# Gated cross-attention followed by a top-two mixture-of-experts feed-forward

A Trainium2 kernel in raw Bass, and a series of changes to it. Each change is traced through the code, then its result is given.

`attention_phase` runs sixteen batch iterations with four head groups each. The tensor engine projects keys and values and forms scores. The scalar engine copies PSUM and takes exponentials. The vector engine does maxima, normalisation and gating, and the pool engine lays out queries and moves rows. Each of these four engines runs its own program with a first, a mid and a last kind of iteration; semaphore thresholds computed from the batch index `b` order the engines, and `par` selects one of two key, value and mask buffers. `expert_phase` then walks `E * ROUNDS` units of 512 slots, skipping inactive ones by a table, with weights and hidden tiles in rings and each operand split into a high and a low part. Finally it gathers each token's two expert rows, weights them, adds the residual and stores the output, with a separate branch for tied gate logits.

## The inputs

The reference program's inputs, by name, type and shape:

~~~text
x: float32 [16, 100, 512]
ctx_1024: float32 [16, 722, 512]
mask_Bx1x1xS2_bf0: bool [16, 1, 1, 722]
g_xattn: float32 [1]
g_ffn: float32 [1]
L0_xattn_W_q: float32 [512, 512]
L0_xattn_b_q: float32 [512]
L0_xattn_W_k: float32 [512, 512]
L0_xattn_b_k: float32 [512]
L0_xattn_W_v: float32 [512, 512]
L0_xattn_b_v: float32 [512]
L0_xattn_W_o: float32 [512, 512]
L0_xattn_b_o: float32 [512]
L0_ffn_W1: float32 [8, 512, 2048]
L0_ffn_b1: float32 [8, 2048]
L0_ffn_W2: float32 [8, 2048, 512]
L0_ffn_b2: float32 [8, 512]
L0_ffn_Wr: float32 [512, 8]
L0_ffn_br: float32 [8]
~~~

## The kernel

This version passes the check below. Parts that the changes do not touch are left out, as marked.

~~~python
from contextlib import ExitStack
import concourse.bass as bass
from concourse import mybir
B, LQ, D = 16, 100, 512
S = 722
H, DK = 16, 32
E, HID = 8, 2048
EPS = 1e-5
SCALE = float(DK) ** -0.5
P = 128
DC = D // P
KT = 122
NT = 6
SP_ = KT * NT
HALF = SP_ // 2
HT = NT // 2
REAL = (HALF, S - HALF)
GH = P // DK
NG = H // GH
NQ = GH * LQ
UK = DC
UH = UK + HT
SLOTS = 512
ROUNDS = 4
ROWS = SLOTS * ROUNDS
NS = SLOTS // P
NJ = HID // P
RAW = 4
RING = 4
MASKED = -3.0e38
OOB = float(1 << 20)
ALU = mybir.AluOpType
ACT = mybir.ActivationFunctionType
AX = mybir.AxisListType
# ... lines 35 to 39 left out
T_PRO = ["xT", "Q", "QT", "bc3"]
T_0 = ["xT", "bc0", "Q", "bc1", "QT", "bc2", "bc3"]
T_MID = ["op", "xT", "bc0", "Q", "rT", "bc1", "rm", "QT", "bc2", "pos", "bc3"]
T_LAST = ["op", "bc0", "rT", "bc1", "rm", "bc2", "pos"]
T_EPI = ["op", "rT", "rm", "pos"]
def t_index(b, kind, name):
    if kind == "pro":
        return T_PRO.index(name)
    if kind == "first":
        return len(T_PRO) + T_0.index(name)
    if kind == "epi":
        return len(T_PRO) + len(T_0) + (B - 2) * len(T_MID) + len(T_LAST) + T_EPI.index(name)
    order = T_MID if kind == "mid" else T_LAST
    return len(T_PRO) + len(T_0) - len(T_MID) + len(T_MID) * b + order.index(name)
def f32(ap):
    return ap.bitcast(F32)
# ... lines 56 to 59 left out
def alone(eng, passed):
    eng.sem_inc(passed, 1)
class Chain:
    def __init__(self, eng, sem, base, passed=None):
        self.eng, self.sem, self.base, self.n, self.passed = eng, sem, base, 0, passed
    def then(self, ins):
        ins.then_inc(self.sem, 1)
        self.n += 1
    def link(self, ins):
        self.then(ins)
        self.eng.wait_ge(self.sem, self.base + self.n)
        if self.passed is not None:
            alone(self.eng, self.passed)
def attention_phase(nc, A):
    with ExitStack() as ctx:
        def sb(name, shape, dt=F32):
            return ctx.enter_context(nc.sbuf_tensor(name, shape, dt))
        def sem(name):
            return ctx.enter_context(nc.semaphore(name))
# ... lines 79 to 140 left out
        pa = [ctx.enter_context(nc.psum_tensor(f"pa{i}", [P, 512], F32)) for i in range(2)]
        psc = [ctx.enter_context(nc.psum_tensor(f"psc{i}", [P, 512], F32)) for i in range(2)]
        pm = ctx.enter_context(nc.psum_tensor("pm", [P, 2, 512], F32))
        po = ctx.enter_context(nc.psum_tensor("po", [P, 512], F32))
        pt = ctx.enter_context(nc.psum_tensor("pt", [P, 512], F32))
# ... lines 146 to 160 left out
        NCONST = 17
# ... lines 162 to 164 left out
        def _(sp):
# ... lines 166 to 179 left out
            def load_mask(b):
                wait(sp, m_used, b)
                alone(sp, A["passed"])
                sp.dma_start(mrow8[:, :], A["mrow"][bass.ds(b, 1), :].rearrange("b s -> (b s)")
                             .partition_broadcast(LQ)).then_inc(m_in, 16)
            def load_res(b):
                wait(sp, x1_out, 16 * b)
                alone(sp, A["passed"])
                wait(sp, ln2_step, N_LN2 * b)
                alone(sp, A["passed"])
                sp.dma_start(x1[:, :], A["x"][bass.ds(b, 1)].rearrange("b l d -> (b l) d")).then_inc(xres_in, 16)
# ... lines 191 to 204 left out
            for dst, src in ((ident, A["ident"]), (tri, A["tri"]), (blockm, A["blockm"]), (rankc, A["rankc"]),
                             (rankv, A["rankv"]), (rowbase, A["rowbase"]), (bq, A["bq"]), (bk, A["bk"]), (bv, A["bv"]),
                             (wr, A["wr"]), (mkey8, A["mkey"]), (thr32, A["thr32"]), (unit32, A["unit32"])):
                sp.dma_start(dst[:], src).then_inc(const_in, 16)
            sp.dma_start(br[:, :], A["br"].partition_broadcast(LQ)).then_inc(const_in, 16)
            sp.dma_start(gbo[:, :], A["bo"].partition_broadcast(LQ)).then_inc(const_in, 16)
            sp.dma_start(gx[:, 0:1], A["gx"].partition_broadcast(P)).then_inc(const_in, 16)
            sp.dma_start(gx[:, 1:2], A["gf"].partition_broadcast(P)).then_inc(const_in, 16)
            load_x(0)
            load_mask(0)
# ... lines 215 to 228 left out
            def bank(k):
                return pa[(UH * half + k) % 2]
            def unit(k):
                if k == 0:
                    wait(pe, v_copy, HT * hh - 1)
                elif k == 1:
                    wait(pe, v_copy, HT * hh)
                elif k < UK + 2:
                    wait(pe, k_lo, UK * hh + k - 1)
                else:
                    wait(pe, v_copy, HT * hh + k - UK - 1)
                if k == 0:
                    wait(pe, c_lo, hh + 1)
                if k < UK:
                    o = bank(k)[:, 0:HALF]
                    n = 0
                    for c in range(DC):
                        wh, wl = wkh[:, c, k * P:(k + 1) * P], wkl[:, c, k * P:(k + 1) * P]
                        for w, x in ((wh, ch[half]), (wh, cl[half]), (wl, ch[half])):
                            last = pe.matmul(o, w, x[:, c, :], start=(n == 0), stop=(n == 3 * DC - 1))
                            n += 1
                else:
                    t = k - UK
                    o = bank(k)[0:KT, 0:D]
                    n = 0
                    for c in range(DC):
                        xh, xl = ch[half][:, c, t * KT:(t + 1) * KT], cl[half][:, c, t * KT:(t + 1) * KT]
                        for x, w in ((xh, wvh), (xl, wvh), (xh, wvl)):
                            last = pe.matmul(o, x, w[:, c, :], start=(n == 0), stop=(n == 3 * DC - 1))
                            n += 1
                last.then_inc(proj_ready, 1)
            return unit
        @block.tensor
        def _(pe):
# ... lines 263 to 299 left out
            def q_transposes(b, kind, nxt):
# ... lines 301 to 304 left out
                last.then_inc(t_ready, 1)
            def max_head(G, kpar, c, h, nxt=None):
                if h == 0:
                    wait(pe, qb_hi, G + 1)
# ... lines 309 to 315 left out
            def broadcast_shift(b, kind, name, G):
                wait(pe, diag_ready, G + 1)
                t_use(b, kind, name)
                pe.matmul(pt[:, 0:NQ], onesr[:, :], diag[:, :, :].rearrange("p h q -> p (h q)"),
                          start=True, stop=True).then_inc(t_ready, 1)
            def scores(G, par, c):
                wait(pe, qb_ready, G + 1)
                q_h = qbh[:, :, :].rearrange("p h q -> p (h q)")
                q_l = qbl[:, :, :].rearrange("p h q -> p (h q)")
                for t in range(NT):
# ... lines 326 to 329 left out
                    pe.matmul(o, k_h, q_l, start=False, stop=False)
                    pe.matmul(o, k_l, q_h, start=False, stop=True).then_inc(s_ready, 1)
            def weigh_values(b, G, par, c):
                if c == 0:
# ... lines 334 to 348 left out
            def out_product(b, kind, prev):
                wait(pe, norm_step, N_NORM * NG * (prev + 1))
                t_use(b, kind, "op")
                for c in range(DC):
                    last = pe.matmul(pt[0:LQ, 0:D], ot[:, c, :], wo[:, c, :], start=(c == 0), stop=(c == DC - 1))
                last.then_inc(t_ready, 1)
            def gate_transposes(b, kind, prev):
                wait(pe, ln2_step, N_LN2 * (prev + 1))
                t_use(b, kind, "rT")
                for c in range(DC):
# ... lines 359 to 366 left out
            def positions(b, kind, prev):
                wait(pe, gate_step, N_GATE * prev + 3)
                t_use(b, kind, "pos")
                pe.matmul(pt[0:LQ, 0:E], tri[:, :], sel[:, :], start=True, stop=True)
                pe.matmul(pt[0:LQ, E:2 * E], ones[0:LQ, 0:LQ], sel[:, :], start=True, stop=True).then_inc(t_ready, 1)
            def iteration(b, kind, par):
                more, prev = kind != "last", kind != "first"
                for g in range(NG):
                    G = NG * b + g
                    scores(G, par, g)
                    if g == 0 and prev:
                        out_product(b, kind, b - 1)
                    unit = pe_units(pe, b + 1, g // 2) if more else None
                    ks = list(range(UK)) if g % 2 == 0 else list(range(UK, UH))
                    for i in range(GH):
                        if more and i < len(ks):
                            unit(ks[i])
                        if g < NG - 1:
                            max_head(G + 1, par, g + 1, i)
                        elif more:
                            max_head(G + 1, 1 - par, 0, i, nxt=b + 1)
                        if i == 0:
                            if more and g == 0:
                                x_transposes(b, kind, b + 1)
                            if more and g == 1:
                                q_product(b, kind, b + 1)
                            if prev and g == 2:
                                gate_product(b, kind, b - 1)
                            if prev and g == 3:
                                positions(b, kind, b - 1)
                        if i == 1 and prev:
                            if g == 1:
                                gate_transposes(b, kind, b - 1)
                        if i == 1 and more and g == 2:
                            q_transposes(b, kind, b + 1)
                    weigh_values(b, G, par, g)
                    if g < NG - 1 or more:
                        broadcast_shift(b, kind, f"bc{g}", G + 1)
            pe.wait_ge(w_lo, 1)
            pe.wait_ge(const_in, 16 * NCONST)
            pe.wait_ge(setup_dve, 1)
            first = pe_units(pe, 0, 0)
            for k in range(UK):
# ... lines 410 to 420 left out
                second(k)
            for h in range(GH):
                max_head(0, 0, 0, h, nxt=0)
            broadcast_shift(0, "pro", "bc3", 0)
            iteration(0, "first", 0)
            pe.wait_ge(w_in[3], 16)
            with pe.Fori(0, (B - 4) // 2) as i:
                iteration(2 * i + 1, "mid", 1)
                iteration(2 * i + 2, "mid", 0)
            iteration(B - 3, "mid", 1)
            iteration(B - 2, "mid", 0)
            iteration(B - 1, "last", 1)
            out_product(B, "epi", B - 1)
            gate_transposes(B, "epi", B - 1)
            gate_product(B, "epi", B - 1)
            positions(B, "epi", B - 1)
        @block.scalar
        def _(act):
            raww = prob[:, :, :].rearrange("p t n -> p (t n)")[:, 0:DC * D]
            def split_weight(n, hi):
                act.wait_ge(w_in[n], 16)
                act.activation(hi[:, :, :].rearrange("p c n -> p (c n)"), raww, ACT.Copy).then_inc(w_hi, 1)
# ... lines 443 to 447 left out
            def unit(b, half, k, par):
                hh = 2 * b + half
                act.wait_ge(proj_ready, UH * hh + k + 1)
                src = pa[(UH * half + k) % 2]
                if k < UK:
                    wait(act, s_ready, NT * NG * (b - 1))
                    act.activation(kh[par][:, k, half * HALF:(half + 1) * HALF], src[:, 0:HALF], ACT.Identity,
                                   bias=bk[:, k:k + 1]).then_inc(k_hi, 1)
                else:
                    wait(act, pv_done, NG * (b - 1))
                    act.activation(vv[par][:, half * HT + k - UK, :], src[0:KT, 0:D], ACT.Copy).then_inc(v_copy, 1)
# ... lines 459 to 464 left out
            def gate_copy(b, kind, prev):
                act.wait_ge(t_ready, t_index(b, kind, "rT") + 1)
                act.activation(x2t[:, :, :].rearrange("p c q -> p (c q)"), pt[:, 0:DC * LQ], ACT.Copy).then_inc(x2t_ready, 1)
            def shift_copy(b, kind, name, G):
                act.wait_ge(t_ready, t_index(b, kind, name) + 1)
                wait(act, s_used, NT * G)
                act.activation(shift[:, :], pt[0:KT, 0:NQ], ACT.Copy).then_inc(shift_ready, 1)
            def exps(b, G):
                for t in range(NT):
                    act.wait_ge(s_used, NT * G + t + 1)
                    alone(act, A["passed"])
                    act.activation(prob[0:KT, t, :], prob[0:KT, t, :], ACT.Exp,
                                   bias=mkey[:, bass.ds(NT * b + t, 1)], scale=SCALE).then_inc(p_ready, 1)
            def gate_exps(prev):
                act.wait_ge(gate_step, N_GATE * prev + 3)
                act.activation(ex[:, :], lg[:, :], ACT.Exp, bias=nm1[:, :]).then_inc(gate_exp, 1)
            def iteration(b, kind, par):
                more, prev = kind != "last", kind != "first"
                for g in range(NG):
                    G = NG * b + g
                    exps(b, G)
                    ks = list(range(UK)) if g % 2 == 0 else list(range(UK, UH))
                    for i in range(GH):
                        if more and i < len(ks):
                            unit(b + 1, g // 2, ks[i], 1 - par)
                        if i == 0 and more and g == 0:
                            x_hi(b, kind, b + 1)
                        if i == 0 and more and g == 1:
                            q_copy(b, kind)
                        if i == 0 and prev and g == 3:
                            gate_exps(b - 1)
                        if i == 1 and prev and g == 1:
                            gate_copy(b, kind, b - 1)
                    if more and g == 0:
                        split_ctx(b + 1, 1)
                    if more and g == 2 and not (isinstance(b, int) and b == B - 2):
                        split_ctx(b + 2, 0)
                    if g < NG - 1 or more:
                        shift_copy(b, kind, f"bc{g}", G + 1)
# ... lines 504 to 515 left out
            q_copy(0, "pro")
            split_ctx(1, 0)
            for k in range(UH):
                unit(0, 1, k, 0)
            shift_copy(0, "pro", "bc3", 0)
            iteration(0, "first", 0)
            with act.Fori(0, (B - 4) // 2) as i:
                iteration(2 * i + 1, "mid", 1)
                iteration(2 * i + 2, "mid", 0)
            iteration(B - 3, "mid", 1)
            iteration(B - 2, "mid", 0)
            iteration(B - 1, "last", 1)
            gate_copy(B, "epi", B - 1)
            gate_exps(B - 1)
        @block.vector
        def _(dve):
# ... lines 532 to 543 left out
            def key_lo(b, half, k, par):
                hh = 2 * b + half
                dve.wait_ge(k_hi, UK * hh + k + 1)
                at = slice(half * HALF, (half + 1) * HALF)
                dve.scalar_tensor_tensor(out=kl[par][:, k, at], in0=pa[(UH * half + k) % 2][:, 0:HALF],
                                         scalar=bk[:, k:k + 1], in1=f32(kh[par][:, k, at]),
                                         op0=ALU.add, op1=ALU.subtract).then_inc(k_lo, 1)
            def head_max(G, h, mpar):
                dve.wait_ge(max_ready, GH * G + h + 1)
                alone(dve, A["passed"])
                dve.tensor_tensor_reduce(junk[:, :, :], pm[0:LQ, :, 0:HALF], mrow[mpar][:, :, :], 1.0, MASKED,
                                         ALU.add, ALU.max, mx[:, h:h + 1]).then_inc(max_used, 1)
            def diagonals(G):
                dve.wait_ge(max_used, GH * (G + 1))
                dve.tensor_tensor(diag[:, :, :], ident[0:LQ, 0:LQ].unsqueeze(1).broadcast_to([LQ, GH, LQ]),
                                  mx[:, :].unsqueeze(2).broadcast_to([LQ, GH, LQ]), ALU.mult).then_inc(diag_ready, 1)
            def normalise(G, c):
                dve.wait_ge(pv_done, G + 1)
# ... lines 562 to 570 left out
            def ln1_apply(b):
                dve.wait_ge(ln1_pow, 2 * (b + 1))
                dve.tensor_scalar(xn[:, :], xn[:, :], mv[:, 0:1], rstd[:, :], ALU.subtract, ALU.mult).then_inc(ln1_step, 1)
            def x_lo(b, kind, nxt):
                dve.wait_ge(xt_hi, nxt + 1)
# ... lines 576 to 582 left out
                                         bq[:, :].unsqueeze(2).broadcast_to([P, NG, LQ]), ALU.add)
                       )
                s.link(dve.tensor_copy(qth[:, :, :], qt[:, :, :]))
                s.link(dve.tensor_tensor(qtl[:, :, :], qt[:, :, :], f32(qth[:, :, :]), ALU.subtract))
            def mask_row(b, par):
                dve.wait_ge(m_in, 16 * (b + 1))
                dve.tensor_scalar(mrow[par][:, :, :].rearrange("p a n -> p (a n)"), mrow8[:, :], MASKED, None,
                                  ALU.mult).then_inc(m_used, 1)
                dve.wait_ge(m_used, b + 1)
            def residual(b, kind, prev):
                dve.wait_ge(t_ready, t_index(b, kind, "op") + 1)
                dve.wait_ge(xres_ready, prev + 1)
                dve.scalar_tensor_tensor(out=x1[:, :], in0=pt[0:LQ, 0:D], scalar=tg[0:LQ, 0:1], in1=x1[:, :],
                                         op0=ALU.mult, op1=ALU.add).then_inc(x1_ready, 1)
                dve.wait_ge(x1_ready, prev + 1)
                s = Chain(dve, ln2_step, N_LN2 * prev, A["passed"])
                s.link(dve.bn_stats(st2[:, :], x1[:, :]))
                s.link(dve.bn_aggr(mv2[:, :], st2[:, :]))
            def ln2_apply(prev):
                dve.wait_ge(ln2_pow, 2 * (prev + 1))
                wait(dve, xn2_out, 16 * prev)
                wait(dve, row_out, 32 * prev)
                dve.tensor_scalar(xn2[:, :], x1[:, :], mv2[:, 0:1], rs2[:, :], ALU.subtract, ALU.mult).then_inc(ln2_step, 1)
            def gate(b, kind, prev):
                dve.wait_ge(t_ready, t_index(b, kind, "rm") + 1)
                s = Chain(dve, gate_step, N_GATE * prev, A["passed"])
                s.link(dve.tensor_tensor(lg[:, :], pt[0:LQ, 0:E], br[:, :], ALU.add))
                s.link(dve.max(m8[:, :], lg[:, :]))
                dve.tensor_scalar(nm1[:, :], m8[:, 0:1], -1.0, None, ALU.mult)
                s.link(dve.tensor_scalar(sel[:, :], lg[:, :], m8[:, 1:2], None, ALU.is_ge))
            def gate_weights(prev):
                dve.wait_ge(gate_exp, prev + 1)
# ... lines 615 to 619 left out
            def slots_of(b, kind, prev):
# ... lines 621 to 634 left out
                dve.tensor_tensor(skv[:, :, :], sk[:, :, :], wgt[:, :].unsqueeze(1).broadcast_to([LQ, E, E]),
                                  ALU.mult).then_inc(idx_ready, 1)
                dve.wait_ge(idx_ready, 4 * prev + 1)
                dve.tensor_reduce(A["w_all"][:, bass.ds(E * prev, E)], skv[:, :, :], AX.X, ALU.add).then_inc(idx_ready, 1)
# ... lines 639 to 642 left out
            def iteration(b, kind, par):
                more, prev = kind != "last", kind != "first"
                for g in range(NG):
                    G = NG * b + g
# ... lines 647 to 677 left out
            split_weight(0, wkh, wkl)
            dve.memset(ones[:, :], 1.0).then_inc(setup_dve, 1)
            dve.memset(zero8[:, :], 0.0)
            dve.memset(seen[:, :], 0.0)
            dve.memset(zero32[:, :], 0.0)
            dve.wait_ge(setup_dve, 1)
            dve.tensor_copy(onesr[:, :], ones[0:LQ, :]).then_inc(setup_dve, 1)
            split_weight(1, wvh, wvl)
            dve.wait_ge(const_in, 16 * NCONST)
            dve.tensor_scalar(mkey[:, :], mkey8[:, :], MASKED, None, ALU.mult).then_inc(setup_dve, 1)
            dve.wait_ge(setup_act, 1)
            dve.tensor_scalar(gbo[:, :], gbo[:, :], tg[0:LQ, 0:1], None, ALU.mult).then_inc(setup_dve, 1)
            ln1_stats(0)
            ln1_apply(0)
            mask_row(0, 0)
            for k in range(UK):
# ... lines 694 to 700 left out
            ln1_apply(1)
            for h in range(GH):
                head_max(0, h, 0)
            diagonals(0)
            dve.wait_ge(setup_dve, 4)
            iteration(0, "first", 0)
            with dve.Fori(0, (B - 4) // 2) as i:
                iteration(2 * i + 1, "mid", 1)
                iteration(2 * i + 2, "mid", 0)
            iteration(B - 3, "mid", 1)
            iteration(B - 2, "mid", 0)
            iteration(B - 1, "last", 1)
            residual(B, "epi", B - 1)
            ln2_apply(B - 1)
            gate(B, "epi", B - 1)
            gate_weights(B - 1)
# ... lines 717 to 736 left out
        def _(pool):
            def lay_queries(G, c, nxt=None):
                if nxt is not None:
                    wait(pool, qt_step, N_QT * (nxt + 1))
                wait(pool, s_ready, NT * G)
                for dst, src, done in ((qbh, qth, qb_hi), (qbl, qtl, qb_ready)):
                    pool.tensor_tensor(dst[:, :, :], f32(src[:, c, :]).unsqueeze(1).broadcast_to([P, GH, LQ]),
                                       blockm[:, :, :], ALU.mult).then_inc(done, 1)
            def sum_tiles(G):
                pool.wait_ge(p_ready, NT * (G + 1))
# ... lines 747 to 754 left out
            def power(n, ready, want, dst, src, done):
                pool.wait_ge(ready, want)
                alone(pool, A["passed"])
                pool.tensor_scalar(dst[:, :], src[:, 1:2], EPS, None, ALU.add).then_inc(done, 1)
                pool.wait_ge(done, 2 * n + 1)
                pool.tensor_tensor(dst[:, :], dst[:, :], mhalf[:, :], ALU.pow).then_inc(done, 1)
# ... lines 761 to 763 left out
            def store_rows(b):
                pool.wait_ge(x1_ready, b + 1)
                alone(pool, A["passed"])
                pool.dma_start(A["x1_d"][bass.ds(b, 1)].rearrange("b l d -> (b l) d"), x1[:, :]).then_inc(x1_out, 16)
                pool.wait_ge(ln2_step, N_LN2 * (b + 1))
                alone(pool, A["passed"])
                pool.dma_start(A["xn2_d"][bass.ds(b, 1)].rearrange("b l d -> (b l) d"), xn2[:, :]).then_inc(xn2_out, 16)
# ... lines 771 to 777 left out
            def iteration(b, kind, par):
                more, prev = kind != "last", kind != "first"
                for g in range(NG):
                    G = NG * b + g
                    if g < NG - 1:
                        lay_queries(G + 1, g + 1)
                    elif more:
                        lay_queries(G + 1, 0, nxt=b + 1)
                    if g == 0 and prev:
                        power(b - 1, ln2_step, N_LN2 * (b - 1) + 2, rs2, mv2, ln2_pow)
                    sum_tiles(G)
                    if g == 2 and more and not (isinstance(b, int) and b == B - 2):
                        power(b + 2, ln1_step, N_LN1 * (b + 2) + 2, rstd, mv, ln1_pow)
                    if g == 1 and prev:
                        store_rows(b - 1)
                    if g == 3:
                        residual_bias(b)
                    if more and g == 0:
                        ctx_lo(b + 1, 1)
                    if more and g == 2 and not (isinstance(b, int) and b == B - 2):
                        ctx_lo(b + 2, 0)
                    if g == 3 and prev:
                        scatter(b - 1)
# ... lines 801 to 806 left out
            pool.wait_ge(const_in, 16 * NCONST)
            ctx_lo(1, 0)
            power(1, ln1_step, N_LN1 + 2, rstd, mv, ln1_pow)
            pool.wait_ge(setup_dve, 4)
            lay_queries(0, 0, nxt=0)
            iteration(0, "first", 0)
            with pool.Fori(0, (B - 4) // 2) as i:
                iteration(2 * i + 1, "mid", 1)
                iteration(2 * i + 2, "mid", 0)
            iteration(B - 3, "mid", 1)
            iteration(B - 2, "mid", 0)
            iteration(B - 1, "last", 1)
            power(B - 1, ln2_step, N_LN2 * (B - 1) + 2, rs2, mv2, ln2_pow)
            store_rows(B - 1)
            scatter(B - 1)
            pool.wait_ge(x1_out, 16 * B)
            pool.wait_ge(xn2_out, 16 * B)
            pool.wait_ge(row_out, 32 * B)
def expert_phase(nc, A):
    with ExitStack() as ctx:
        def sb(name, shape, dt=F32):
            return ctx.enter_context(nc.sbuf_tensor(name, shape, dt))
        def sem(name):
            return ctx.enter_context(nc.semaphore(name))
# ... lines 831 to 845 left out
        pix = [sb(f"pix{i}", [LQ, 2], I32) for i in range(2)]
        tix, tiw = sb("tix", [LQ, E], I32), sb("tiw", [LQ, E])
        pt = [ctx.enter_context(nc.psum_tensor(f"ptx{i}", [P, 512], F32)) for i in range(2)]
        ph = [ctx.enter_context(nc.psum_tensor(f"ph{i}", [P, 512], F32)) for i in range(2)]
        py = ctx.enter_context(nc.psum_tensor("py", [P, NS, 512], F32))
        raw_in = [sem(f"raw_in{i}") for i in range(RAW)]
        xr_in, econst_in, y_out = sem("xr_in"), sem("econst_in"), sem("y_out")
        pair_in = [sem(f"pair_in{i}") for i in range(2)]
        res_in = [sem(f"res_in{i}") for i in range(2)]
        o_out = [sem(f"o_out{i}") for i in range(2)]
        dispatched, index_ready, tie_in, tie_step = sem("dispatched"), sem("index_ready"), sem("tie_in"), sem("tie_step")
        e_hi, e_lo = sem("e_hi"), sem("e_lo")
        xt_ready, xt_copied, xt_split = sem("xt_ready"), sem("xt_copied"), sem("xt_split")
        h_ready, h_gelu, h_hi, h_lo, w2_done = sem("h_ready"), sem("h_gelu"), sem("h_hi"), sem("h_lo"), sem("w2_done")
        y_copied, pair_step, pair_done = sem("y_copied"), sem("pair_step"), sem("pair_done")
        C_LO, C_W2, C_XT, C_XS, C_GELU, C_HLO, C_YC = 2 * RAW, RING, DC, 2, 2, 2, 1
        table, w_all, i_all = A["table"], A["w_all"], A["i_all"]
        NU = E * ROUNDS
        block = ctx.enter_context(nc.Block())
        def over_units(eng, unit):
            with eng.Fori(0, E) as e:
                with eng.Fori(0, ROUNDS) as r:
                    active = eng.value_load(table[0:1, bass.ds(e * ROUNDS + r, 1)], min_val=0, max_val=1)
                    before = eng.value_load(table[0:1, bass.ds(e * ROUNDS + r + NU, 1)], min_val=0, max_val=NU)
                    with eng.If(active > 0):
                        unit(e, r, before)
        @block.sync
        def _(sp):
            sp.dma_start(ident[:, :], A["ident"]).then_inc(econst_in, 16)
            sp.dma_start(b1[:, :].rearrange("p (e j) -> p e j", e=E), A["b1"].rearrange("e p j -> p e j")).then_inc(econst_in, 16)
            sp.dma_start(b2[:, :], A["b2"].partition_broadcast(P)).then_inc(econst_in, 16)
            sp.wait_ge(dispatched, 1)
            def unit(e, r, n):
                sp.wait_ge(xt_ready, C_XT + DC * n)
                alone(sp, A["passed"])
                sp.dma_start(xr[:, :, :], A["slots"][bass.ds(e * ROWS + r * SLOTS, SLOTS), :]
                             .rearrange("(s p) d -> p s d", p=P)).then_inc(xr_in, 16)
                for q in range(NJ // 2):
                    sp.wait_ge(e_lo, C_LO + NJ * n + 2 * (q - RAW) + 2)
                    alone(sp, A["passed"])
                    for m, w in enumerate(("W1", "W2")):
                        sp.dma_start(wraw[q % RAW][:, m, :, :], A[w][bass.ds(e, 1), :, 2 * q:2 * q + 2, :]
                                     .rearrange("e p j n -> (e p) j n")).then_inc(raw_in[q % RAW], 16)
            over_units(sp, unit)
            with sp.Fori(0, B // 2) as i:
                for par in range(2):
                    sp.wait_ge(o_out[par], 16 * i)
                    alone(sp, A["passed"])
                    sp.dma_start(xo[par][:, :], A["x1_d"][bass.ds(2 * i + par, 1)].rearrange("b l d -> (b l) d")).then_inc(res_in[par], 16)
        @block.tensor
        def _(pe):
            pe.sem_inc(xt_ready, C_XT)
            pe.sem_inc(w2_done, C_W2)
            pe.wait_ge(econst_in, 48)
            def unit(e, r, n):
                pe.wait_ge(xr_in, 16 * n + 16)
                for c in range(DC):
                    pe.wait_ge(xt_split, C_XS + DC * n + c - 1)
                    for s in range(NS):
                        last = pe.transpose(pt[c % 2][:, s * P:(s + 1) * P], xr[:, s, c * P:(c + 1) * P], ident[:, :])
                    last.then_inc(xt_ready, 1)
                pe.wait_ge(xt_split, C_XS + DC * n + DC)
                def first(j):
                    pe.wait_ge(e_lo, C_LO + NJ * n + j + 1)
                    pe.wait_ge(h_gelu, C_GELU + NJ * n + j - 1)
                    k = 0
                    for c in range(DC):
                        w_h, w_l = wh[j % RING][:, 0, c * P:(c + 1) * P], wl[j % RING][:, 0, c * P:(c + 1) * P]
                        for w, x in ((w_h, xh), (w_h, xl), (w_l, xh)):
                            last = pe.matmul(ph[j % 2][:, :], w, x[:, c, :], start=(k == 0), stop=(k == 3 * DC - 1))
                            k += 1
                    last.then_inc(h_ready, 1)
                def second(j):
                    pe.wait_ge(h_lo, C_HLO + NJ * n + j + 1)
                    if j == 0:
                        pe.wait_ge(y_copied, C_YC + n)
                    a, b = j == 0, j == NJ - 1
                    for s in range(NS):
                        h_h, h_l = hh[j % RING][:, s * P:(s + 1) * P], hl[j % RING][:, s * P:(s + 1) * P]
                        pe.matmul(py[:, s, :], h_h, wh[j % RING][:, 1, :], start=a, stop=False)
                        pe.matmul(py[:, s, :], h_h, wl[j % RING][:, 1, :], start=False, stop=False)
                        last = pe.matmul(py[:, s, :], h_l, wh[j % RING][:, 1, :], start=False, stop=b)
                    last.then_inc(w2_done, 1)
                for j in range(NJ + 2):
                    if j < NJ:
                        first(j)
                    if j >= 2:
                        second(j - 2)
            over_units(pe, unit)
        @block.scalar
        def _(act):
            act.sem_inc(h_gelu, C_GELU)
            act.wait_ge(econst_in, 48)
            def unit(e, r, n):
                def high(j):
                    q = j // 2
                    act.wait_ge(raw_in[q % RAW], 64 * n + 32 * (q // RAW) + 32)
                    act.wait_ge(w2_done, C_W2 + NJ * n + j - RING + 1)
                    act.activation(wh[j % RING][:, :, :], wraw[q % RAW][:, :, j % 2, :], ACT.Copy).then_inc(e_hi, 1)
                high(0)
                high(1)
                for c in range(DC):
                    act.wait_ge(xt_ready, C_XT + DC * n + c + 1)
                    act.activation(xh[:, c, :], pt[c % 2][:, :], ACT.Copy).then_inc(xt_copied, 1)
                for j in range(NJ):
                    if j + 2 < NJ:
                        high(j + 2)
                    act.wait_ge(h_ready, NJ * n + j + 1)
                    act.wait_ge(h_lo, C_HLO + NJ * n + j - 1)
                    alone(act, A["passed"])
                    act.activation(hid[j % 2][:, :], ph[j % 2][:, :], ACT.Gelu,
                                   bias=b1[:, bass.ds(e * NJ + j, 1)]).then_inc(h_gelu, 1)
            over_units(act, unit)
            with act.Fori(0, B // 2) as i:
                for par in range(2):
                    act.wait_ge(pair_done, 2 * i + par + 1)
                    act.dma_start(A["out"][bass.ds(2 * i + par, 1)].rearrange("b l d -> (b l) d"), y1[par][:, :]).then_inc(o_out[par], 16)
            for par in range(2):
                act.wait_ge(o_out[par], 16 * (B // 2))
        @block.vector
        def _(dve):
            dve.sem_inc(xt_split, C_XS)
            dve.sem_inc(h_lo, C_HLO)
            dve.sem_inc(y_copied, C_YC)
            dve.wait_ge(econst_in, 48)
            def unit(e, r, n):
                for c in range(DC):
                    dve.wait_ge(xt_copied, DC * n + c + 1)
                    dve.tensor_tensor(xl[:, c, :], pt[c % 2][:, :], f32(xh[:, c, :]), ALU.subtract).then_inc(xt_split, 1)
                for j in range(NJ):
                    dve.wait_ge(h_gelu, C_GELU + NJ * n + j + 1)
                    dve.wait_ge(w2_done, C_W2 + NJ * n + j - RING + 1)
                    dve.tensor_copy(hh[j % RING][:, :], hid[j % 2][:, :]).then_inc(h_hi, 1)
                    dve.wait_ge(h_hi, NJ * n + j + 1)
                    dve.tensor_tensor(hl[j % RING][:, :], hid[j % 2][:, :], f32(hh[j % RING][:, :]),
                                      ALU.subtract).then_inc(h_lo, 1)
                dve.wait_ge(w2_done, C_W2 + NJ * n + NJ)
                dve.wait_ge(y_out, 16 * n)
                dve.tensor_tensor(y[:, :, :], py[:, :, :], b2[:, bass.ds(e * D, D)].unsqueeze(1).broadcast_to([P, NS, D]),
                                  ALU.add).then_inc(y_copied, 1)
            over_units(dve, unit)
            with dve.Fori(0, B // 2) as i:
                for par in range(2):
                    dve.wait_ge(res_in[par], 16 * i + 16)
                    dve.wait_ge(pair_in[par], 32 * i + 32)
                    dve.scalar_tensor_tensor(out=y0[par][:, :], in0=y0[par][:, :], scalar=w_all[:, bass.ds(2 * E * i + E * par, 1)],
                                             in1=xo[par][:, :], op0=ALU.mult, op1=ALU.add).then_inc(pair_step, 1)
                    dve.wait_ge(pair_step, 2 * i + par + 1)
                    dve.scalar_tensor_tensor(out=y1[par][:, :], in0=y1[par][:, :], scalar=w_all[:, bass.ds(2 * E * i + E * par + 1, 1)],
                                             in1=y0[par][:, :], op0=ALU.mult, op1=ALU.add).then_inc(pair_done, 1)
        @block.gpsimd
        def _(pool):
            pool.sem_inc(e_lo, C_LO)
            tie = pool.value_load(table[0:1, 3 * NU + 1:3 * NU + 2], min_val=0, max_val=1)
            total = pool.value_load(table[0:1, 3 * NU:3 * NU + 1], min_val=1, max_val=NU)
            last_unit = pool.value_load(table[0:1, 3 * NU + 2:3 * NU + 3], min_val=0, max_val=NU - 1)
            with pool.If(tie > 0):
                with pool.Fori(0, B) as b:
                    pool.dma_start(y0[0][:, :], A["xn2_d"][bass.ds(b, 1)].rearrange("b l d -> (b l) d")).then_inc(tie_in, 16)
                    pool.wait_ge(tie_in, 16 * (E - 1) * b + 16)
# ... lines 1006 to 1015 left out
            def unit(e, r, n):
                for j in range(NJ):
                    pool.wait_ge(e_hi, NJ * n + j + 1)
                    pool.tensor_tensor(wl[j % RING][:, :, :], wraw[(j // 2) % RAW][:, :, j % 2, :], f32(wh[j % RING][:, :, :]),
                                       ALU.subtract).then_inc(e_lo, 1)
                    if j == 3:
                        before = pool.value_load(table[0:1, bass.ds(e * ROUNDS + r + 2 * NU, 1)], min_val=0, max_val=NU - 1)
                        with pool.If(n > 0):
                            pool.wait_ge(y_copied, C_YC + n)
                            alone(pool, A["passed"])
                            pool.dma_start(A["slots"][bass.ds(before * SLOTS, SLOTS), :].rearrange("(s p) d -> p s d", p=P),
                                           y[:, :, :]).then_inc(y_out, 16)
            over_units(pool, unit)
            pool.wait_ge(y_copied, C_YC + total)
            alone(pool, A["passed"])
            pool.dma_start(A["slots"][bass.ds(last_unit * SLOTS, SLOTS), :].rearrange("(s p) d -> p s d", p=P),
                           y[:, :, :]).then_inc(y_out, 16)
            pool.wait_ge(y_out, 16 * total)
            alone(pool, A["passed"])
            with pool.Fori(0, B // 2) as i:
                for par in range(2):
                    pool.wait_ge(o_out[par], 16 * i)
                    alone(pool, A["passed"])
                    pool.tensor_copy(pix[par][:, :], i_all[:, bass.ds(2 * E * i + E * par, 2)]).then_inc(index_ready, 1)
                    pool.wait_ge(index_ready, 2 * i + par + 1)
                    alone(pool, A["passed"])
                    for k, dst in enumerate((y0[par], y1[par])):
                        pool.indirect_dma_start(dst[:, :], None, A["slots"], bass.IndirectOffsetOnAxis(ap=pix[par][:, k:k + 1], axis=0),
                                                bounds_check=E * ROWS - 1, oob_is_err=False).then_inc(pair_in[par], 16)
            with pool.If(tie > 0):
                for par in range(2):
                    pool.wait_ge(o_out[par], 16 * (B // 2))
                    alone(pool, A["passed"])
                with pool.Fori(0, B) as b:
                    t_in, t_st = 16 * E * b + 16 * B * (E - 1), (3 * (E - 2) + 1) * b + B
                    pool.dma_start(y0[0][:, :], A["out"][bass.ds(b, 1)].rearrange("b l d -> (b l) d")).then_inc(tie_in, 16)
                    pool.wait_ge(tie_in, t_in + 16)
                    alone(pool, A["passed"])
# ... lines 1054 to 1057 left out
                    for k in range(2, E):
# ... lines 1059 to 1064 left out
                        alone(pool, A["passed"])
                        pool.tensor_scalar(y0[1][:, :], y0[1][:, :], tiw[:, k:k + 1], None, ALU.mult).then_inc(tie_step, 1)
                        pool.wait_ge(tie_step, t_st + 3 * (k - 2) + 3)
                        alone(pool, A["passed"])
# ... lines 1069 to 1075 left out
def gated_block(nc, A):
    A["slots"] = nc.dram_tensor("expert_slots", [E * ROWS, D], F32, kind="Internal").ap()
    A["x1_d"] = nc.dram_tensor("after_attention", [B, LQ, D], F32, kind="Internal").ap()
    A["xn2_d"] = nc.dram_tensor("normalised", [B, LQ, D], F32, kind="Internal").ap()
    with ExitStack() as ctx:
        A["w_all"] = ctx.enter_context(nc.sbuf_tensor("w_all", [LQ, B * E], F32))
        A["i_all"] = ctx.enter_context(nc.sbuf_tensor("i_all", [LQ, B * E], I32))
        A["table"] = ctx.enter_context(nc.sbuf_tensor("table", [1, 3 * E * ROUNDS + 3], I32))
        A["zero"] = ctx.enter_context(nc.sbuf_tensor("zero", [P, D], F32))
        A["passed"] = ctx.enter_context(nc.semaphore("passed"))
        attention_phase(nc, A)
        expert_phase(nc, A)
def kernel(x, ctx_1024, mask_Bx1x1xS2_bf0, g_xattn, g_ffn, L0_xattn_W_q, L0_xattn_b_q, L0_xattn_W_k, L0_xattn_b_k,
# ... lines 1089 to 1091 left out
    import concourse.bacc as bacc
    from concourse.bass_utils import run_bass_kernel_spmd
    def rows(a):
        return np.asarray(a).T.reshape(DC, P, -1).transpose(1, 0, 2)
    def columns(a):
        return np.asarray(a).reshape(DC, P).T
    mask = np.pad(np.asarray(mask_Bx1x1xS2_bf0).reshape(B, S), ((0, 0), (0, SP_ - S)), constant_values=True).view(np.uint8)
    u = np.arange(E * ROUNDS, dtype=np.float32)
    arrays = {
        "x": np.asarray(x),
        "ctx": np.asarray(ctx_1024).transpose(0, 2, 1).reshape(B, DC, P, S).transpose(0, 2, 1, 3),
        "mrow": mask,
        "mkey": mask.reshape(B, NT, KT).transpose(2, 0, 1).reshape(KT, B * NT),
        "gx": np.asarray(g_xattn), "gf": np.asarray(g_ffn),
# ... lines 1106 to 1123 left out
    for name, a in arrays.items():
        a = np.ascontiguousarray(a)
        feeds[f"in_{name}"] = a
        aps[name] = nc.dram_tensor(f"in_{name}", a.shape, mybir.dt.from_np(a.dtype), kind="ExternalInput").ap()
    aps["out"] = nc.dram_tensor("out", (B, LQ, D), F32, kind="ExternalOutput").ap()
# ... lines 1129 to 1132 left out
~~~

## The check

Each version is built for the chip and then run in the instruction-level simulator with its race detector on. The run must end, and the outputs must be finite and agree with the reference within bounds. A version can fail by a data race (a PSUM bank conflict among them), a semaphore race, a deadlock, NaN or inf, wrong values, a read of memory that it has not written, or a refusal by the build. The simulator fills memory that was never written with NaN and refuses most reads of bytes that still belong to an earlier tile.

## Change 1, to the kernel above

~~~diff
--- before.py
+++ after.py
@@ -424,10 +424,10 @@
             broadcast_shift(0, "pro", "bc3", 0)
             iteration(0, "first", 0)
             pe.wait_ge(w_in[3], 16)
-            with pe.Fori(0, (B - 4) // 2) as i:
+            iteration(1, "mid", 1)
+            with pe.Fori(1, B // 2 - 1) as i:
+                iteration(2 * i, "mid", 0)
                 iteration(2 * i + 1, "mid", 1)
-                iteration(2 * i + 2, "mid", 0)
-            iteration(B - 3, "mid", 1)
             iteration(B - 2, "mid", 0)
             iteration(B - 1, "last", 1)
             out_product(B, "epi", B - 1)
@@ -519,10 +519,10 @@
                 unit(0, 1, k, 0)
             shift_copy(0, "pro", "bc3", 0)
             iteration(0, "first", 0)
-            with act.Fori(0, (B - 4) // 2) as i:
+            iteration(1, "mid", 1)
+            with act.Fori(1, B // 2 - 1) as i:
+                iteration(2 * i, "mid", 0)
                 iteration(2 * i + 1, "mid", 1)
-                iteration(2 * i + 2, "mid", 0)
-            iteration(B - 3, "mid", 1)
             iteration(B - 2, "mid", 0)
             iteration(B - 1, "last", 1)
             gate_copy(B, "epi", B - 1)
~~~

The tensor and scalar engines now run iteration 1 ahead of their loop and loop over pairs (2i, 2i+1), while the vector and pool engines keep their pairing. Two things are to be checked: whether every engine still runs iterations 1 to B-1 once, in order and with the same `par`, and whether `t_index` and the thresholds computed from `b` keep their values at a loop start of 1.

With `B = 16`, `Fori(1, B // 2 - 1)` runs i = 1 to 6, so `2 * i` takes 2, 4, up to 12 and `2 * i + 1` takes 3, 5, up to 13. `iteration(1, "mid", 1)` stands before it, and 14 and 15 follow. The vector and pool loops run i = 0 to 5 and cover 1 to 12, then 13, 14 and 15. On all four engines an odd `b` carries `par` 1 and an even one `par` 0.

For kind "mid", `t_index` is 4 + 7 - 11 + 11 * b plus the place in `T_MID`. That gives base 11 at b = 1, directly after the eleven entries of `T_PRO` and `T_0`, and 22 * i at `2 * i`. `exps` waits for 24 * b + 6 * g + t + 1 on `s_used`, and `unit` for 7 * (2 * b + half) + k + 1 on `proj_ready`. All are totals in `b`, so neither the loop start nor another engine's pairing enters.

The guard `isinstance(b, int) and b == B - 2` still meets 14 as an integer. Iteration 13, now a loop value, still calls `split_ctx(b + 2, 0)`.

Verdict: it passes the check.

Result: the version passed the check.

## Change 2, on top of change 1

This one passes the check and is taken as given; a later change starts from it.

~~~diff
--- before.py
+++ after.py
@@ -704,10 +704,10 @@
             diagonals(0)
             dve.wait_ge(setup_dve, 4)
             iteration(0, "first", 0)
-            with dve.Fori(0, (B - 4) // 2) as i:
+            iteration(1, "mid", 1)
+            with dve.Fori(1, B // 2 - 1) as i:
+                iteration(2 * i, "mid", 0)
                 iteration(2 * i + 1, "mid", 1)
-                iteration(2 * i + 2, "mid", 0)
-            iteration(B - 3, "mid", 1)
             iteration(B - 2, "mid", 0)
             iteration(B - 1, "last", 1)
             residual(B, "epi", B - 1)
@@ -810,10 +810,10 @@
             pool.wait_ge(setup_dve, 4)
             lay_queries(0, 0, nxt=0)
             iteration(0, "first", 0)
-            with pool.Fori(0, (B - 4) // 2) as i:
+            iteration(1, "mid", 1)
+            with pool.Fori(1, B // 2 - 1) as i:
+                iteration(2 * i, "mid", 0)
                 iteration(2 * i + 1, "mid", 1)
-                iteration(2 * i + 2, "mid", 0)
-            iteration(B - 3, "mid", 1)
             iteration(B - 2, "mid", 0)
             iteration(B - 1, "last", 1)
             power(B - 1, ln2_step, N_LN2 * (B - 1) + 2, rs2, mv2, ln2_pow)
@@ -849,7 +849,7 @@
         ph = [ctx.enter_context(nc.psum_tensor(f"ph{i}", [P, 512], F32)) for i in range(2)]
         py = ctx.enter_context(nc.psum_tensor("py", [P, NS, 512], F32))
         raw_in = [sem(f"raw_in{i}") for i in range(RAW)]
-        xr_in, econst_in, y_out = sem("xr_in"), sem("econst_in"), sem("y_out")
+        xr_in, y_out = sem("xr_in"), sem("y_out")
         pair_in = [sem(f"pair_in{i}") for i in range(2)]
         res_in = [sem(f"res_in{i}") for i in range(2)]
         o_out = [sem(f"o_out{i}") for i in range(2)]
@@ -858,7 +858,7 @@
         xt_ready, xt_copied, xt_split = sem("xt_ready"), sem("xt_copied"), sem("xt_split")
         h_ready, h_gelu, h_hi, h_lo, w2_done = sem("h_ready"), sem("h_gelu"), sem("h_hi"), sem("h_lo"), sem("w2_done")
         y_copied, pair_step, pair_done = sem("y_copied"), sem("pair_step"), sem("pair_done")
-        C_LO, C_W2, C_XT, C_XS, C_GELU, C_HLO, C_YC = 2 * RAW, RING, DC, 2, 2, 2, 1
+        C_LO, C_W2, C_XT, C_XS, C_GELU, C_HLO, C_YC, C_YO, C_OUT = 2 * RAW, RING, DC, 2, 2, 2, 1, 16, 16
         table, w_all, i_all = A["table"], A["w_all"], A["i_all"]
         NU = E * ROUNDS
         block = ctx.enter_context(nc.Block())
@@ -871,9 +871,6 @@
                         unit(e, r, before)
         @block.sync
         def _(sp):
-            sp.dma_start(ident[:, :], A["ident"]).then_inc(econst_in, 16)
-            sp.dma_start(b1[:, :].rearrange("p (e j) -> p e j", e=E), A["b1"].rearrange("e p j -> p e j")).then_inc(econst_in, 16)
-            sp.dma_start(b2[:, :], A["b2"].partition_broadcast(P)).then_inc(econst_in, 16)
             sp.wait_ge(dispatched, 1)
             def unit(e, r, n):
                 sp.wait_ge(xt_ready, C_XT + DC * n)
@@ -889,14 +886,14 @@
             over_units(sp, unit)
             with sp.Fori(0, B // 2) as i:
                 for par in range(2):
-                    sp.wait_ge(o_out[par], 16 * i)
+                    sp.wait_ge(o_out[par], C_OUT + 16 * i)
                     alone(sp, A["passed"])
                     sp.dma_start(xo[par][:, :], A["x1_d"][bass.ds(2 * i + par, 1)].rearrange("b l d -> (b l) d")).then_inc(res_in[par], 16)
         @block.tensor
         def _(pe):
             pe.sem_inc(xt_ready, C_XT)
             pe.sem_inc(w2_done, C_W2)
-            pe.wait_ge(econst_in, 48)
+            pe.wait_ge(o_out[0], 16)
             def unit(e, r, n):
                 pe.wait_ge(xr_in, 16 * n + 16)
                 for c in range(DC):
@@ -935,7 +932,9 @@
         @block.scalar
         def _(act):
             act.sem_inc(h_gelu, C_GELU)
-            act.wait_ge(econst_in, 48)
+            act.dma_start(ident[:, :], A["ident"]).then_inc(o_out[0], 16)
+            act.dma_start(b1[:, :].rearrange("p (e j) -> p e j", e=E), A["b1"].rearrange("e p j -> p e j")).then_inc(o_out[1], 16)
+            act.wait_ge(o_out[1], 16)
             def unit(e, r, n):
                 def high(j):
                     q = j // 2
@@ -961,13 +960,13 @@
                     act.wait_ge(pair_done, 2 * i + par + 1)
                     act.dma_start(A["out"][bass.ds(2 * i + par, 1)].rearrange("b l d -> (b l) d"), y1[par][:, :]).then_inc(o_out[par], 16)
             for par in range(2):
-                act.wait_ge(o_out[par], 16 * (B // 2))
+                act.wait_ge(o_out[par], C_OUT + 16 * (B // 2))
         @block.vector
         def _(dve):
             dve.sem_inc(xt_split, C_XS)
             dve.sem_inc(h_lo, C_HLO)
             dve.sem_inc(y_copied, C_YC)
-            dve.wait_ge(econst_in, 48)
+            dve.wait_ge(y_out, 16)
             def unit(e, r, n):
                 for c in range(DC):
                     dve.wait_ge(xt_copied, DC * n + c + 1)
@@ -980,7 +979,7 @@
                     dve.tensor_tensor(hl[j % RING][:, :], hid[j % 2][:, :], f32(hh[j % RING][:, :]),
                                       ALU.subtract).then_inc(h_lo, 1)
                 dve.wait_ge(w2_done, C_W2 + NJ * n + NJ)
-                dve.wait_ge(y_out, 16 * n)
+                dve.wait_ge(y_out, C_YO + 16 * n)
                 dve.tensor_tensor(y[:, :, :], py[:, :, :], b2[:, bass.ds(e * D, D)].unsqueeze(1).broadcast_to([P, NS, D]),
                                   ALU.add).then_inc(y_copied, 1)
             over_units(dve, unit)
@@ -996,6 +995,7 @@
         @block.gpsimd
         def _(pool):
             pool.sem_inc(e_lo, C_LO)
+            pool.dma_start(b2[:, :], A["b2"].partition_broadcast(P)).then_inc(y_out, 16)
             tie = pool.value_load(table[0:1, 3 * NU + 1:3 * NU + 2], min_val=0, max_val=1)
             total = pool.value_load(table[0:1, 3 * NU:3 * NU + 1], min_val=1, max_val=NU)
             last_unit = pool.value_load(table[0:1, 3 * NU + 2:3 * NU + 3], min_val=0, max_val=NU - 1)
@@ -1030,11 +1030,11 @@
             alone(pool, A["passed"])
             pool.dma_start(A["slots"][bass.ds(last_unit * SLOTS, SLOTS), :].rearrange("(s p) d -> p s d", p=P),
                            y[:, :, :]).then_inc(y_out, 16)
-            pool.wait_ge(y_out, 16 * total)
+            pool.wait_ge(y_out, C_YO + 16 * total)
             alone(pool, A["passed"])
             with pool.Fori(0, B // 2) as i:
                 for par in range(2):
-                    pool.wait_ge(o_out[par], 16 * i)
+                    pool.wait_ge(o_out[par], C_OUT + 16 * i)
                     alone(pool, A["passed"])
                     pool.tensor_copy(pix[par][:, :], i_all[:, bass.ds(2 * E * i + E * par, 2)]).then_inc(index_ready, 1)
                     pool.wait_ge(index_ready, 2 * i + par + 1)
~~~

## Change 3, to the kernel above

~~~diff
--- before.py
+++ after.py
@@ -896,7 +896,7 @@
         def _(pe):
             pe.sem_inc(xt_ready, C_XT)
             pe.sem_inc(w2_done, C_W2)
-            pe.wait_ge(econst_in, 48)
+            pe.wait_ge(o_out[0], 16)
             def unit(e, r, n):
                 pe.wait_ge(xr_in, 16 * n + 16)
                 for c in range(DC):
@@ -935,7 +935,9 @@
         @block.scalar
         def _(act):
             act.sem_inc(h_gelu, C_GELU)
-            act.wait_ge(econst_in, 48)
+            act.dma_start(ident[:, :], A["ident"]).then_inc(o_out[0], 16)
+            act.dma_start(b1[:, :].rearrange("p (e j) -> p e j", e=E), A["b1"].rearrange("e p j -> p e j")).then_inc(o_out[1], 16)
+            act.wait_ge(o_out[1], 16)
             def unit(e, r, n):
                 def high(j):
                     q = j // 2
~~~

The scalar engine now also loads `ident` and `b1`, counted on `o_out[0]` and `o_out[1]`, and the tensor and scalar engines wait there instead of on `econst_in`. Two things are to be checked: whether `ident` and `b1` have no write unordered against another write or a read, and whether the later `o_out[par]` waits still imply that the output stores they stand for have finished.

SP opens its block with `sp.dma_start(ident[:, :], A["ident"])` and the `b1` load, both counted on `econst_in`. The scalar engine now issues DMAs to the same two destinations after only `act.sem_inc(h_gelu, C_GELU)`; its wait on `econst_in` is gone. The Trainium skill's page on DMA states that only a waited completion semaphore orders two DMAs. Neither issuer waits for the other, so two writes of `ident` are unordered, and two of `b1` likewise. Both copies carry the same source bytes, so this overlap alone would leave correct constants on a chip.

`o_out[par]` starts with 16 from a load, while `sp.wait_ge(o_out[par], 16 * i)` and pool's equal wait are unchanged. At i = 1 the load alone meets 16, so no store is implied; the scalar engine's closing 128 is one store short of 144. That is a second fault, but those lines come after every unit. The loads open the block, so the write race on `ident` is met first.

Verdict: it fails with a data race.

Result: the version failed with a data race.

~~~text
RaceCondition: Single-core race (core 0)
WRITE(identx) without proper synchronization with prior op WRITE(identx) that updates econst_in to 16, but this WRITE only waited on econst_in >= 0. Both are SDMA packets (numbered per (queue, engine) ring, over the whole run, in the order their producers registered them): prior is packets on HWDGE queue of SP (qSPDynamicHW) engines 0,1,2,3,4,5,6,7,8,9,10,11,12,13,14,15 (#117 on engine 0); current is packets on HWDGE queue of Activation (qActDynamicHW) engines 0,1,2,3,4,5,6,7,8,9,10,11,12,13,14,15 (#0 on engine 0): different DMA queues, and nothing but a waited semaphore orders packets across  [cut]
[cut]
~~~

## Change 4, on top of change 2

~~~diff
--- before.py
+++ after.py
@@ -595,7 +595,7 @@
                 dve.scalar_tensor_tensor(out=x1[:, :], in0=pt[0:LQ, 0:D], scalar=tg[0:LQ, 0:1], in1=x1[:, :],
                                          op0=ALU.mult, op1=ALU.add).then_inc(x1_ready, 1)
                 dve.wait_ge(x1_ready, prev + 1)
-                s = Chain(dve, ln2_step, N_LN2 * prev, A["passed"])
+                s = Chain(dve, ln2_step, N_LN2 * prev)
                 s.link(dve.bn_stats(st2[:, :], x1[:, :]))
                 s.link(dve.bn_aggr(mv2[:, :], st2[:, :]))
             def ln2_apply(prev):
@@ -605,7 +605,7 @@
                 dve.tensor_scalar(xn2[:, :], x1[:, :], mv2[:, 0:1], rs2[:, :], ALU.subtract, ALU.mult).then_inc(ln2_step, 1)
             def gate(b, kind, prev):
                 dve.wait_ge(t_ready, t_index(b, kind, "rm") + 1)
-                s = Chain(dve, gate_step, N_GATE * prev, A["passed"])
+                s = Chain(dve, gate_step, N_GATE * prev)
                 s.link(dve.tensor_tensor(lg[:, :], pt[0:LQ, 0:E], br[:, :], ALU.add))
                 s.link(dve.max(m8[:, :], lg[:, :]))
                 dve.tensor_scalar(nm1[:, :], m8[:, 0:1], -1.0, None, ALU.mult)
@@ -684,7 +684,7 @@
             dve.tensor_copy(onesr[:, :], ones[0:LQ, :]).then_inc(setup_dve, 1)
             split_weight(1, wvh, wvl)
             dve.wait_ge(const_in, 16 * NCONST)
-            dve.tensor_scalar(mkey[:, :], mkey8[:, :], MASKED, None, ALU.mult).then_inc(setup_dve, 1)
+            dve.tensor_scalar(mkey[:, :], mkey8[:, :], -3.0e38, 4.0, ALU.mult, ALU.mult).then_inc(setup_dve, 1)
             dve.wait_ge(setup_act, 1)
             dve.tensor_scalar(gbo[:, :], gbo[:, :], tg[0:LQ, 0:1], None, ALU.mult).then_inc(setup_dve, 1)
             ln1_stats(0)
@@ -704,10 +704,10 @@
             diagonals(0)
             dve.wait_ge(setup_dve, 4)
             iteration(0, "first", 0)
-            iteration(1, "mid", 1)
-            with dve.Fori(1, B // 2 - 1) as i:
-                iteration(2 * i, "mid", 0)
+            with dve.Fori(0, (B - 4) // 2) as i:
                 iteration(2 * i + 1, "mid", 1)
+                iteration(2 * i + 2, "mid", 0)
+            iteration(B - 3, "mid", 1)
             iteration(B - 2, "mid", 0)
             iteration(B - 1, "last", 1)
             residual(B, "epi", B - 1)
@@ -1044,7 +1044,7 @@
                                                 bounds_check=E * ROWS - 1, oob_is_err=False).then_inc(pair_in[par], 16)
             with pool.If(tie > 0):
                 for par in range(2):
-                    pool.wait_ge(o_out[par], 16 * (B // 2))
+                    pool.wait_ge(o_out[par], C_OUT + 16 * (B // 2))
                     alone(pool, A["passed"])
                 with pool.Fori(0, B) as b:
                     t_in, t_st = 16 * E * b + 16 * B * (E - 1), (3 * (E - 2) + 1) * b + B
@@ -1095,7 +1095,7 @@
         return np.asarray(a).T.reshape(DC, P, -1).transpose(1, 0, 2)
     def columns(a):
         return np.asarray(a).reshape(DC, P).T
-    mask = np.pad(np.asarray(mask_Bx1x1xS2_bf0).reshape(B, S), ((0, 0), (0, SP_ - S)), constant_values=True).view(np.uint8)
+    mask = np.pad(np.asarray(mask_Bx1x1xS2_bf0).reshape(B, S), ((0, 0), (0, SP_ - S)), constant_values=True)
     u = np.arange(E * ROUNDS, dtype=np.float32)
     arrays = {
         "x": np.asarray(x),
~~~

Two chains drop `passed`, `mkey` is scaled by -3.0e38 and then 4.0, the vector loop is re-paired, the tie wait gains `C_OUT`, and `mask` loses its `uint8` view. Two things are to be checked: whether `mkey`, built from `mask` in its own dtype, gives `exps` a bias yielding zero or finite `prob`, and whether the links in `residual` and `gate` stay ordered without `passed`.

`mask` is padded from 722 to 732 columns with True, and `mkey` lays its elements out as `KT` = 122 rows by `B * NT` columns. Dropping the one-byte view changes no host byte, so a padding key is still 1. The vector prologue now multiplies `mkey8` by -3.0e38 and then by 4.0, which takes a 1 to -1.2e39. Fp32 ends near 3.4e38, so the element becomes -inf. Padding falls on rows 112 to 121 of every column `NT * b + 5`, whatever the input mask is.

`exps` reads that column as `bias=mkey[:, bass.ds(NT * b + t, 1)]`, first in iteration 0 at t = 5. The Trainium skill's ScalarE page gives exp(-inf) as 0, so on a chip `prob` would be zero there and unharmed. The check fails a version for inf, and the bias operand `mkey` holds it.

In `link`, `self.then(ins)` and `self.eng.wait_ge(self.sem, self.base + self.n)` stand outside `if self.passed is not None:`. The chains in `residual` and `gate` therefore stay ordered; the -inf in `mkey` is what breaks this version.

Verdict: it produces NaN or inf.

Result: the version produced NaN or inf.

~~~text
NonfiniteError: mkey has 10 nonfinite elements, 8.19672131147541%
~~~
